# A change to a kernel

A Trainium2 kernel in raw Bass. Each change is traced through the code before it is run; then its result is given, and at the end why.

## The inputs

From the reference program:

~~~python
kernel_name = 'mk_xattn_ffn_d4_seqx_r8_80b630'
~~~

The reference program's inputs, by name, type and shape:

~~~text
x: float32 [16, 256, 128]
ctx_1024: float32 [16, 1601, 128]
mask_SxS_bc0: bool [256, 256]
mask_Bx1xSxS2_ik1: int32 [16, 1, 256, 1601]
L0_xattn_Wq: float32 [128, 128]
L0_xattn_bq: float32 [128]
L0_xattn_Wk: float32 [128, 128]
L0_xattn_bk: float32 [128]
L0_xattn_Wv: float32 [128, 128]
L0_xattn_bv: float32 [128]
L0_xattn_Wo: float32 [128, 128]
L0_xattn_bo: float32 [128]
L0_ffn_rhs: float32 [128, 128]
L1_xattn_Wq: float32 [128, 128]
L1_xattn_Wk: float32 [128, 128]
L1_xattn_Wv: float32 [128, 128]
L1_xattn_hist_W: float32 [128, 256]
L1_xattn_hist_b: float32 [256]
L1_xattn_hist_ln_g: float32 [256]
L1_xattn_hist_ln_b: float32 [256]
L1_xattn_ctx_W1: float32 [256, 64]
L1_xattn_ctx_b1: float32 [64]
L1_xattn_ctx_W2: float32 [64, 1]
L1_xattn_ctx_b2: float32 [1]
L1_xattn_kg_W1: float32 [256, 128]
L1_xattn_kg_b1: float32 [128]
L1_xattn_kg_ln_g: float32 [128]
L1_xattn_kg_ln_b: float32 [128]
L1_xattn_kg_W2: float32 [128, 144]
L1_xattn_kg_b2: float32 [144]
L1_xattn_proj_W: float32 [128, 128]
L1_xattn_proj_b: float32 [128]
L1_ffn_Wr: float32 [128, 8]
L1_ffn_br: float32 [8]
L1_ffn_W1: float32 [8, 128, 512]
L1_ffn_b1: float32 [8, 512]
L1_ffn_W2: float32 [8, 512, 128]
L1_ffn_b2: float32 [8, 128]
L2_xattn_Wq: float32 [128, 128]
L2_xattn_bq: float32 [128]
L2_xattn_Wk: float32 [128, 128]
L2_xattn_bk: float32 [128]
L2_ffn_Wr: float32 [8, 128]
L2_ffn_W1: float32 [8, 128, 512]
L2_ffn_W2: float32 [8, 512, 128]
L3_xattn_Wq: float32 [128, 128]
L3_xattn_bq: float32 [128]
L3_xattn_Wk: float32 [128, 128]
L3_xattn_bk: float32 [128]
L3_xattn_Wv: float32 [128, 128]
L3_xattn_bv: float32 [128]
L3_xattn_Wo: float32 [128, 128]
L3_xattn_bo: float32 [128]
L3_ffn_w1: float32 [512, 128]
L3_ffn_conv_w: float32 [512, 1, 3]
L3_ffn_conv_b: float32 [512]
L3_ffn_w2: float32 [128, 512]
~~~

## The kernel

This version passes the check below. Parts that the changes do not touch are left out, as marked.

~~~python
from contextlib import ExitStack
import concourse.bass as bass
from concourse import mybir
F32 = mybir.dt.float32
BF16 = mybir.dt.bfloat16
I32 = mybir.dt.int32
U8 = mybir.dt.uint8
ACT = mybir.ActivationFunctionType
ALU = mybir.AluOpType
AX = mybir.AxisListType
P = 128
B, S, D = 16, 256, 128
# ... lines 13 to 23 left out
NTERM = 6
# ... lines 25 to 43 left out
def wait(engine, sem, count):
    if count.r is None and count.c <= 0:
        return
    engine.wait_ge(sem, count.v)
def own_wait(engine, sem, count, passed):
    wait(engine, sem, count)
    if count.r is not None:
        engine.sem_inc(passed, 1)
# ... lines 52 to 180 left out
def head_operands_stage(nc, stage, XT, wq, bq, qs, parts=Q_PART):
    C = 512
    NC = TOK // C
    with Scope(nc, stage) as sc:
# ... lines 185 to 191 left out
        passed = sc.sem("passed")
# ... lines 193 to 196 left out
        def _(sp):
# ... lines 198 to 200 left out
            with sp.Fori(0, NC // 2) as c2:
                for u in range(2):
# ... lines 203 to 205 left out
                    for t in range(NTERM):
                        sp.dma_start(qs[:, t, bass.ts(c, C)], part[parts[t]][:, u, :]).then_inc(stored[u], 16)
            for u in range(2):
                sp.wait_ge(stored[u], 16 * NTERM * NC // 2)
# ... lines 210 to 234 left out
        def _(dve):
            def split(c, u):
# ... lines 237 to 239 left out
                nc.vector.tensor_tensor(q[:, u, :], q[:, u, :], part[0][:, u, :], ALU.subtract).then_inc(step, 1)
# ... lines 241 to 243 left out
                nc.vector.tensor_tensor(part[2][:, u, :], q[:, u, :], part[1][:, u, :], ALU.subtract).then_inc(step, 1)
            for c in range(2):
                split(c, c)
            with dve.Fori(1, NC // 2) as c2:
                for u in range(2):
                    dve.wait_ge(stored[u], 16 * NTERM * c2)
                    split(c2 * 2 + u, u)
# ... lines 251 to 262 left out
PER_BATCH = {"turn_o": 4, "turn_on": 1, "out_proj": 1, "turn_max": 2, "k": 4, "v": 4}
class Step:
    def __init__(self, i, parity, fin=True, exp=True, top=True, prep=True):
        self.i, self.u = i, parity
        self.fin, self.exp, self.top, self.prep = fin, exp, top, prep
    def use(self, kind, n):
        if kind in ("turn_on", "out_proj") or (kind, n) == ("turn_o", 3):
            return self.fin, self.i - 1
        if kind == "turn_o" or (kind, n) == ("turn_max", 1):
            return self.exp, self.i
        if kind in ("v", "turn_max"):
            return self.top, self.i + 1
        return self.prep, self.i + 2
# ... lines 276 to 279 left out
        for at in range(slot - 1, -1, -1):
# ... lines 281 to 283 left out
def run_steps(engine, emit):
    def at(i):
        return Count(None, 0, i)
    emit(Step(at(-2), 0, fin=False, exp=False, top=False))
    emit(Step(at(-1), 1, fin=False, exp=False))
    emit(Step(at(0), 0, fin=False))
# ... lines 290 to 293 left out
    emit(Step(at(14), 0, prep=False))
    emit(Step(at(15), 1, prep=False, top=False))
    emit(Step(at(16), 0, prep=False, top=False, exp=False))
# ... lines 297 to 303 left out
def attention_stage(nc, stage, A, R, w, qs, ks, mrow, masked):
    SCALE = float(HD) ** -0.5
    X = R["X"]
    with Scope(nc, stage) as sc:
# ... lines 308 to 311 left out
        k32 = sc.sb("k32", [P, S2])
        kpart = [sc.sb(f"kpart{k}", [P, S2], BF16) for k in range(3)]
# ... lines 314 to 319 left out
        on = sc.sb("on", [P, QT, H, HD])
# ... lines 321 to 328 left out
        if masked:
# ... lines 330 to 338 left out
        cleared = sc.sem("cleared")
        ctx_loaded = [sc.sem(f"ctx_loaded{u}") for u in range(2)]
        full = {k: sc.sem(f"{k}_full") for k in PER_BATCH}
        done = {k: sc.sem(f"{k}_done") for k in PER_BATCH}
        split = sc.sem("split")
        ks_stored = sc.sem("ks_stored")
        kq_loaded = [[sc.sem(f"kq_loaded{u}{h}") for h in range(2)] for u in range(2)]
        top_full, top_done = sc.sem("top_full"), sc.sem("top_done")
        neg_done = sc.sem("neg_done")
        msplit = sc.sem("msplit")
        m_stored = sc.sem("m_stored")
        m_loaded = [sc.sem(f"m_loaded{h}") for h in range(2)]
        sc_full, exp_done, pv_done, o_done = (sc.sem(n) for n in ("sc_full", "exp_done", "pv_done", "o_done"))
        rl_done, xo_done, x_done = sc.sem("rl_done"), sc.sem("xo_done"), sc.sem("x_done")
        if masked:
            mb_loaded, mb_done, mt_loaded, mt_done = (
                sc.sem(n) for n in ("mb_loaded", "mb_done", "mt_loaded", "mt_done"))
        NDMA = 6
        o_cleared = sc.sem("o_cleared")
        passed, passed_v = sc.sem("passed"), sc.sem("passed_v")
        NCLEAR = 10
        block = sc.block()
        def count(kind, n, b):
            return b * PER_BATCH[kind] + (n + 1)
        @block.sync
        def _(sp):
            for dst, src in ((wk, "wk"), (wv, "wv"), (wo, "wo"), (bk, "bk"), (bv, "bv")):
                sp.dma_start(dst[:, :], w[src]).then_inc(w_loaded, 16)
            sp.dma_start(bo[:, :], w["bo"].partition_broadcast(P)).then_inc(w_loaded, 16)
            sp.wait_ge(cleared, NCLEAR)
            def load_half(b, u, half):
                pairs = slice(half * HALF, (half + 1) * HALF)
                for g in range(2):
                    rows = slice(64 * g, 64 * g + HD * NTERM)
                    k_src = ks[u].rearrange("(p g d) t n -> g (d t) p n", g=2, d=HD)[g]
                    sp.dma_start(K6[u][rows, pairs, :], k_src[:, pairs, :]).then_inc(kq_loaded[u][half], 16)
                    q_src = qs.rearrange("(p g d) t n -> g (d t) p n", g=2, d=HD)[g][:, pairs, bass.ts(b.v, S)]
                    for dst in (QM[u], QE[u]):
                        d = dst[rows, :, :].rearrange("r (p g) n -> r g p n", g=2)[:, g, pairs, :]
                        sp.dma_start(d, q_src).then_inc(kq_loaded[u][half], 16)
            def load_max(b, u, half):
                n = b * 2 + half
                own_wait(sp, msplit, n * 3 + 3, passed)
                for part, src in enumerate((mhi, mlo)):
                    sp.dma_start(mrow[half, part], src[:, :]).then_inc(m_stored, 16)
                own_wait(sp, m_stored, n * 32 + 32, passed)
                pairs = slice(half * HALF, (half + 1) * HALF)
                for g in range(2):
                    row = 64 * g + HD * NTERM
                    d = QE[u][row:row + 2, :, :].rearrange("r (p g) n -> r g p n", g=2)[:, g, pairs, :]
                    src = mrow[half].rearrange("a (g p q) n -> a g p (q n)", g=2, q=QT)[:, g]
                    sp.dma_start(d, src).then_inc(m_loaded[half], 16)
            def emit(s):
                if s.prep:
                    b = s.i + 2
                    own_wait(sp, full["v"], (b - 1) * 4, passed)
                    sp.dma_start(ctx[s.u][:, :], A["ctxT"][b.v]).then_inc(ctx_loaded[s.u], 16)
                if s.top:
                    b = s.i + 1
                    own_wait(sp, sc_full, s.i * NSLOT, passed)
                    load_half(b, 1 - s.u, 1)
                if s.exp:
                    load_max(s.i, s.u, 1)
                if s.prep:
                    b = s.i + 2
                    own_wait(sp, split, b * 4 + 4, passed)
                    own_wait(sp, kq_loaded[s.u][1], b.half() * (16 * NDMA), passed)
                    for t in range(NTERM):
                        sp.dma_start(ks[s.u][:, t, :], kpart[K_PART[t]][:, :]).then_inc(ks_stored, 16)
                    own_wait(sp, ks_stored, b * (16 * NTERM) + 16 * NTERM, passed)
                    own_wait(sp, sc_full, s.i * NSLOT + 2 * KT, passed)
                    load_half(b, s.u, 0)
                if s.top:
                    load_max(s.i + 1, 1 - s.u, 0)
            run_steps(sp, emit)
        @block.gpsimd
        def _(pool):
            for t in QM + QE:
                nc.gpsimd.memset(t[:, :, :], 0.0).then_inc(cleared, 1)
            for t in V:
                nc.gpsimd.memset(t[:, :, :, :], 1.0).then_inc(cleared, 1)
            pool.wait_ge(cleared, 6)
            for t in K6:
                for row in (32, 96):
                    nc.gpsimd.memset(t[row:row + 32, :, :], 1.0).then_inc(cleared, 1)
# ... lines 424 to 440 stand in the diff
                    view = mask_in[:, 0:6 * S].rearrange("p (t q) -> p t q", q=S)
                    for n in range(3):
                        src = A["maskT"][b.v]
                        if n < 2:
                            src = src[768 * n:768 * (n + 1), :].rearrange("(t p) q -> p t q", p=P)
                            into, dst, rows = view, MT[1 - s.u][:, 6 * n:6 * n + 6, :], P
                        else:
                            src = src[(KT - 1) * P:S2, :]
                            into, dst, rows = view[0:LAST, 0, :], MT[1 - s.u][0:LAST, KT - 1, :], LAST
                        if n:
                            own_wait(pool, mt_done, b * 3 + n, passed)
                        elif not (s.i.r is None and s.i.c == -1):
                            own_wait(pool, mb_done, b * 2 + 2, passed)
                        else:
                            pool.wait_ge(mb_done, 2)
                        pool.dma_start(into, src).then_inc(mt_loaded, 16)
                        own_wait(pool, mt_loaded, b * 48 + 16 * (n + 1), passed)
                        convert(dst, into, rows, mt_done)
                if masked and s.prep:
                    b = s.i + 2
                    own_wait(pool, top_done, (s.i + 1) * NCH, passed)
                    for n in range(QT):
                        if n:
                            own_wait(pool, mb_done, b * 2 + n, passed)
                        else:
                            own_wait(pool, mt_done, (s.i + 2) * 3, passed)
# ... lines 467 to 472 stand in the diff
            act.wait_ge(w_loaded, 6 * 16)
            act.wait_ge(cleared, NCLEAR)
            def exp(s, slot):
                t = slot % KT
                rows = rows_of(t)
                wait(act, sc_full, s.i * NSLOT + slot + 1)
                wait(act, pv_done, s.i * NSLOT + slot - 1)
                nc.scalar.activation(E[slot % 2][0:rows, :, :], sc_ps[slot % 2][0:rows, :, :], ACT.Exp,
                                     scale=SCALE).then_inc(exp_done, 1)
            def read_shared(s, kind, n):
                b = s.use(kind, n)[1]
                if kind == "k":
                    at, width = K_COLS[n]
                    wait(act, full["k"], count("k", n, b))
                    wait(act, split, b * 4)
                    nc.scalar.activation(k32[:, at:at + width], sh_ps[:, 0:width], ACT.Identity,
                                         bias=bk[:, 0:1]).then_inc(done["k"], 1)
                elif kind == "v":
                    wait(act, full["v"], count("v", n, b))
                    wait(act, pv_done, (b - 1) * NSLOT)
                    tiles, rows = (4, P) if n < 3 else (1, LAST)
                    nc.scalar.activation(
                        V[1 - s.u][0:rows, 4 * n:4 * n + tiles, :, 0:HD],
                        sh_ps[0:rows, 0:tiles * D].rearrange("p (t h d) -> p t h d", h=H, d=HD),
                        ACT.Copy).then_inc(done["v"], 1)
                elif kind == "turn_on":
                    wait(act, full["turn_on"], count("turn_on", 0, b))
                    nc.scalar.activation(oT[:, :], sh_ps[:, 0:S], ACT.Identity, bias=bv[:, 0:1])\
                        .then_inc(done["turn_on"], 1)
            def emit(s):
                for slot in range(NSLOT):
                    if s.exp:
                        exp(s, slot)
                    if slot and s.shared(slot - 1):
                        read_shared(s, *s.shared(slot - 1))
            run_steps(act, emit)
        @block.vector
        def _(dve):
            nc.vector.memset(o_ps[:, :], 0.0).then_inc(o_cleared, 1)
            dve.wait_ge(w_loaded, 6 * 16)
            def row_max(s, c):
                b = s.i + 1
                h, qt, at, col, j = chunk_place(c)
                wait(dve, top_full, b * NCH + c + 1)
                if masked:
                    if b.r is not None:
                        dve.sem_inc(passed_v, 1)
                    nc.vector.tensor_tensor_reduce(
                        out=junk[:, c % 2, :], in0=mx_ps[c % 2][:, 0:CH], in1=MB[1 - s.u][:, qt, at:at + CH],
                        scale=1.0, scalar=-3.0e38, op0=ALU.add, op1=ALU.max,
                        accum_out=mpart[:, col, j:j + 1]).then_inc(top_done, 1)
                else:
                    nc.vector.reduce_max(mpart[:, col, j:j + 1], mx_ps[c % 2][:, 0:CH], AX.X).then_inc(top_done, 1)
            def negate_max(b, half):
                wait(dve, top_done, b * NCH + (half + 1) * NCH // 2)
                wait(dve, full["turn_max"], count("turn_max", half, b - 1))
                nc.vector.tensor_reduce(negm[:, half, :], mpart[:, 16 * half:16 * half + 16, :], axis=AX.X,
                                        op=ALU.max, negate=True).then_inc(neg_done, 1)
            def copy_o(b, quad):
                wait(dve, pv_done, b * NSLOT + (quad + 1) * KT)
                wait(dve, full["turn_o"], b * 4 + quad)
                nc.vector.tensor_copy(osb[:, :], o_ps[:, 0:S]).then_inc(o_done, 1)
            def read_shared(s, kind, n):
                b = s.use(kind, n)[1]
                if kind == "turn_o":
                    wait(dve, full[kind], count(kind, n, b))
                    o = sh_ps[:, 0:QT * P].rearrange("p (q h r) -> p q h r", q=QT, h=4)
                    nc.vector.reciprocal(rl[:, :, :], o[:, :, :, HD]).then_inc(rl_done, 1)
                    wait(dve, rl_done, b * 4 + (n + 1))
                    if n == 0:
                        wait(dve, full["turn_on"], b)
                    nc.vector.tensor_tensor(on[:, :, 4 * n:4 * n + 4, :], o[:, :, :, 0:HD],
                                            rl[:, :, :].unsqueeze(3).broadcast_to([P, QT, 4, HD]),
                                            ALU.mult).then_inc(done[kind], 1)
                elif kind == "out_proj":
                    wait(dve, full[kind], count(kind, 0, b))
                    wait(dve, x_done, b)
                    xb = X[:, bass.ds((b * QT).v, QT), :]
                    nc.vector.tensor_tensor(xo[:, :, :], sh_ps[:, 0:QT * D].rearrange("p (q d) -> p q d", q=QT),
                                            xb, ALU.add).then_inc(done[kind], 1)
                    wait(dve, done[kind], count(kind, 0, b))
                    nc.vector.tensor_tensor(xb, xo[:, :, :], bo[:, :].unsqueeze(1).broadcast_to([P, QT, D]),
                                            ALU.add).then_inc(x_done, 1)
                elif kind == "turn_max":
                    m = b * 2 + n
                    wait(dve, full[kind], count(kind, n, b))
# ... lines 559 to 561 left out
                    nc.vector.tensor_tensor(mrest[:, :], sh_ps[0:16, 0:P], mhi[:, :], ALU.subtract)\
# ... lines 563 to 566 left out
                    dve.sem_inc(done[kind], 1)
            def emit(s):
                for slot in range(NSLOT):
                    quad, t = divmod(slot, KT)
                    if s.top:
                        if masked and slot == 0:
                            wait(dve, mb_done, (s.i + 1) * 2 + 2)
                        for c in chunks_of(slot):
                            row_max(s, c)
                    if t == 0:
                        if quad == 0 and s.fin:
                            copy_o(s.i - 1, 3)
                        if quad > 0 and s.exp:
                            copy_o(s.i, quad - 1)
                    if slot == 3 and s.exp:
# ... lines 582 to 588 left out
        def _(pe):
            pe.wait_ge(w_loaded, 6 * 16)
            pe.wait_ge(cleared, NCLEAR)
            pe.wait_ge(o_cleared, 1)
            def scores(s, slot):
# ... lines 594 to 596 left out
                for e in range(2):
                    pair = 2 * quad + e
                    out = sc_ps[slot % 2][0:rows, e, :]
                    last = nc.tensor.matmul(out, K6[s.u][:, pair, t * P:t * P + rows],
                                            QE[s.u][:, 2 * pair:2 * pair + 2, :].rearrange("p h q -> p (h q)"),
                                            start=True, stop=not masked)
                    if masked:
# ... lines 604 to 624 left out
            def use_shared(s, slot, kind, n):
                b = s.use(kind, n)[1]
                (pk, pn), pb = s.before(slot)
                wait(pe, done[pk], count(pk, pn, pb))
# ... lines 629 to 656 left out
            def emit(s):
                for slot in range(NSLOT):
                    chunks = list(chunks_of(slot)) if s.top else []
                    if s.exp:
                        if slot == 0:
                            wait(pe, m_loaded[0], s.i * 32 + 32)
                            wait(pe, done["v"], s.i * 4 + 4)
                            if masked:
# ... lines 665 to 670 left out
                    for n, c in enumerate(chunks):
                        if c == NCH // 2:
                            wait(pe, kq_loaded[1 - s.u][1], ((s.i + 1).half() + 1) * (16 * NDMA))
                        if n == len(chunks) - 1 and s.exp and slot:
                            product(s, slot - 1)
                        top_scores(s, c)
                    if not chunks and s.exp and slot:
# ... lines 678 to 680 left out
                if s.exp:
# ... lines 682 to 819 left out
def top1_router_stage(nc, stage, A, R, XT, coef):
    X = R["X"]
    with Scope(nc, stage) as sc:
# ... lines 823 to 871 left out
        def _(dve):
# ... lines 873 to 883 left out
            link(nc.vector.tensor_tensor(lg[:, :, :], lg[:, :, :], top[:, :].unsqueeze(2).broadcast_to(shape), ALU.subtract))
# ... lines 885 to 896 left out
def top2_router_stage(nc, stage, A, R, XT, coef):
    SHARE = 2 * TOK // NE
    with Scope(nc, stage) as sc:
# ... lines 900 to 902 left out
        before = sc.sb("before", [P, P])
# ... lines 904 to 907 left out
        at = [sc.sb(f"at{k}", [P, NT]) for k in range(2)]
# ... lines 909 to 946 left out
        def _(dve):
# ... lines 948 to 966 left out
            tt(gap[:, :], top[1][:, :], top[0][:, :], ALU.subtract)
# ... lines 968 to 990 left out
            for k in range(2):
# ... lines 992 to 996 left out
                tt(tmp[:, :, :], over[:, :, 0:NE], over[:, :, 1:NE + 1], ALU.subtract)
# ... lines 998 to 1000 left out
def expert_ffn_stage(nc, stage, R, XT, coef, W1, W2, b1, func):
# ... lines 1002 to 1005 left out
    with Scope(nc, stage) as sc:
# ... lines 1007 to 1015 left out
        passed = sc.sem("passed")
        block = sc.block()
        @block.sync
        def _(sp):
# ... lines 1020 to 1026 left out
            with sp.Fori(0, NE // 2 - 1) as r:
                for v in range(2):
                    own_wait(sp, product, Count(r, 2 * NC, (v + 1) * NC + 1), passed)
# ... lines 1030 to 1276 left out
def wide_attention_stage(nc, stage, A, R, XT):
# ... lines 1278 to 1281 left out
    with Scope(nc, stage) as sc:
# ... lines 1283 to 1300 left out
        proj, proj_kept, scored, maxed, negated, expd, turned, kept_a, kept_v, summed, recip, added, passed = (
            sc.sem(n) for n in ("proj", "proj_kept", "scored", "maxed", "negated", "expd", "turned", "kept_a",
                                "kept_v", "summed", "recip", "added", "passed"))
# ... lines 1304 to 1311 left out
        def _(sp):
# ... lines 1313 to 1318 left out
            def emit(b, u, nxt, after):
                if nxt:
                    own_wait(sp, summed, b * 2, passed)
                    context_rows_dma(nc, sp, rows[1 - u], A["ctx"][(b + 1).v], r_loaded[1 - u])
                if after:
                    own_wait(sp, proj, (b + 1) * NPROJ, passed)
# ... lines 1325 to 1387 left out
        def _(act):
# ... lines 1389 to 1397 left out
            def exp(n, qt):
                wait(act, negated, n * 2 + 2)
                for j, (at, width) in enumerate(K_COLS):
                    nc.scalar.activation(E[qt][:, at:at + width], s_ps[j][:, 0:width], ACT.Exp, scale=SCALE,
                                         bias=negm[:, qt, 1:2]).then_inc(expd, 1)
            def emit(b, u, nxt, after):
                for qt in range(QT):
# ... lines 1405 to 1415 left out
                    if qt == 0 or nxt:
                        exp(n + 1, 1 - qt)
# ... lines 1418 to 1421 left out
            exp(first, 0)
# ... lines 1423 to 1455 left out
def history_kernels_stage(nc, stage, A, R, taps):
# ... lines 1457 to 1461 left out
    with Scope(nc, stage) as sc:
# ... lines 1463 to 1500 left out
        weighed, aw_kept, pmax, allmax, negmax, exped, summed, pooled, cc_kept, passed, stored = (
            sc.sem(n) for n in ("weighed", "aw_kept", "pmax", "allmax", "negmax", "exped", "summed", "pooled",
                                "cc_kept", "passed", "stored"))
# ... lines 1504 to 1520 left out
        def _(sp):
# ... lines 1522 to 1533 left out
            def emit(b, u, prev, cur, nxt):
                if nxt and not (b.r is None and b.c == B - 2):
                    own_wait(sp, projected, b * NF + NF, passed)
# ... lines 1537 to 1541 left out
        NW = 14 * 16
        @block.gpsimd
        def _(pool):
            nc.gpsimd.memset(ones[:, :], 1.0).then_inc(made, 1)
            nc.gpsimd.memset(eps[:, :], LN_EPS).then_inc(made, 1)
            nc.gpsimd.memset(aw[:, :, :], -BIG).then_inc(made, 1)
            def emit(b, u, prev, cur, nxt):
                for g in range(NG if cur else 1):
                    if cur:
                        tiles, rows = group(g)
                        own_wait(pool, centred, b * NG + (g + 1), passed)
                        if g == 0:
                            own_wait(pool, scaled, b + 1, passed)
                        g_rows = pre[u][0:rows, tiles[0]:tiles[-1] + 1, :]
                        shape = [rows, len(tiles), C]
                        nc.gpsimd.tensor_tensor(g_rows, g_rows, rstd[0:rows, u, tiles[0]:tiles[-1] + 1]
                                                .unsqueeze(2).broadcast_to(shape), ALU.mult).then_inc(divided, 1)
                        own_wait(pool, divided, b * NG + (g + 1), passed)
                        nc.gpsimd.tensor_tensor(g_rows, g_rows, hbeta[0:rows, :].unsqueeze(1).broadcast_to(shape),
                                                ALU.add).then_inc(normed, 1)
                    if g == min(1, NG * cur) and prev:
                        p = b - 1
                        own_wait(pool, pmax, p + 1, passed)
                        nc.gpsimd.partition_all_reduce(amax[:, 1 - u, 1:2], amax[:, 1 - u, 0:1], channels=P,
                                                       reduce_op=bass.bass_isa.ReduceOp.max).then_inc(allmax, 1)
            run(pool, emit)
        @block.tensor
        def _(pe):
            pe.wait_ge(w_loaded, NW)
            pe.wait_ge(made, 3)
            def fill(b, u, f):
                if f == 0:
                    wait(pe, c_loaded[u], b.half() * 16 + 16)
                wait(pe, biased, b * NF + (f if f == 0 else f - 1))
                for t in range(2 * f, min(2 * f + 2, KT)):
                    rows = rows_of(t)
                    last = nc.tensor.matmul(h_ps[f % 2][0:rows, t % 2, :], ctxT[u][:, t * P:t * P + rows], hw[:, :],
                                            start=True, stop=True)
                last.then_inc(projected, 1)
            def turn(b, u, g):
                tiles, rows = group(g)
                wait(pe, eh_done, b * NG + (g + 1))
                wait(pe, kept, b * NG + g)
                for half in range(2):
                    for t in tiles:
                        last = nc.tensor.transpose(t_ps[half][:, (t % 4) * P:(t % 4) * P + rows],
                                                   eh[u][0:rows, t, half * P:(half + 1) * P],
                                                   R["ident"][0:rows, 0:rows])
                last.then_inc(turned, 1)
            def mix(b, g):
                width = 4 * P if g < NG - 1 else LAST
                wait(pe, kept, b * NG + (g + 1))
                wait(pe, h1_done, b * NG + g)
                for half in range(2):
                    last = nc.tensor.matmul(w_ps[0:C4, 0:width], w1[:, half, :], ehT[g % 2][:, half, 0:width],
                                            start=(half == 0), stop=(half == 1))
                last.then_inc(mixed, 1)
            def weigh(b, g):
                tiles, rows = group(g)
                wait(pe, h1_done, b * NG + (g + 1))
                if g == 0:
                    wait(pe, aw_kept, b)
                for t in tiles:
                    k = (t % 4) * P
                    last = nc.tensor.matmul(aw_ps[0:rows, t:t + 1], h1T[:, k:k + rows], w2[:, :],
                                            start=True, stop=True)
                if g == NG - 1:
                    last.then_inc(weighed, 1)
            def emit(b, u, prev, cur, nxt):
                for g in range(NG if cur else 1):
                    if nxt:
                        for f in fills_behind(g)[:2]:
                            fill(b + 1, 1 - u, f)
                    if cur:
                        turn(b, u, g)
                    before = (b - 1, NG - 1) if g == 0 else (b, g - 1)
                    if g or prev:
                        mix(*before)
                    if nxt:
                        for f in fills_behind(g)[2:]:
# ... lines 1622 to 1628 stand in the diff
            def pool_rows(p, u):
                nc.tensor.matmul(cc_ps[:, 2:3], ones[:, :], esum[:, u, 0:1], start=True, stop=True)
                for half in range(2):
                    for t in range(KT):
                        rows = rows_of(t)
                        last = nc.tensor.matmul(cc_ps[:, half:half + 1], eh[u][0:rows, t, half * P:(half + 1) * P],
                                                e[0:rows, u, t:t + 1], start=(t == 0), stop=(t == KT - 1))
                last.then_inc(pooled, 1)
            first = Count(None, 0, 0)
            for f in range(NF):
                fill(first, 0, f)
            run(pe, emit)
            pe.wait_ge(cc_kept, B)
            for half in range(2):
                last = nc.tensor.matmul(w_ps[0:B, 0:D], cc[:, half, :], kw1[:, half, :],
                                        start=(half == 0), stop=(half == 1))
            last.then_inc(mlp, 1)
            pe.wait_ge(act_mlp, 2)
            nc.tensor.transpose(t_ps[0][:, 0:B], g1[:, :], R["ident"][0:B, 0:B]).then_inc(mlp, 1)
            pe.wait_ge(mstep, 7)
            nc.tensor.matmul(w_ps[0:B, 0:H * 9], gT[:, :], kw2[:, :], start=True, stop=True).then_inc(mlp, 1)
        @block.scalar
        def _(act):
            act.wait_ge(made, 3)
            act.wait_ge(w_loaded, NW)
            def root(b, u):
                wait(act, aggr, b * KT + KT)
                nc.scalar.activation(sd[:, u, :], mv[u][:, :, 1], ACT.Sqrt, bias=eps[:, 0:1]).then_inc(rooted, 1)
            def exp(b, u):
                wait(act, negmax, b + 1)
                nc.scalar.activation(e[:, u, :], aw[:, u, :], ACT.Exp, bias=amax[:, u, 2:3]).then_inc(e_done, 1)
            def gelu(b, u, g):
                tiles, rows = group(g)
                wait(act, normed, b * NG + (g + 1))
                if g == 0:
                    wait(act, pooled, b - 1)
                nc.scalar.activation(eh[u][0:rows, tiles[0]:tiles[-1] + 1, :],
                                     pre[u][0:rows, tiles[0]:tiles[-1] + 1, :], ACT.Gelu).then_inc(eh_done, 1)
            def keep(b, g):
                width = 4 * P if g < NG - 1 else LAST
                wait(act, turned, b * NG + (g + 1))
                wait(act, mixed, b * NG + (g - 1))
                nc.scalar.activation(ehT[g % 2][:, 0, 0:width], t_ps[0][:, 0:width], ACT.Copy)
                nc.scalar.activation(ehT[g % 2][:, 1, 0:width], t_ps[1][:, 0:width], ACT.Copy).then_inc(kept, 1)
            def mixed_gelu(b, g):
                width = 4 * P if g < NG - 1 else LAST
                wait(act, mixed, b * NG + (g + 1))
                nc.scalar.activation(h1T[:, 0:width], w_ps[0:C4, 0:width], ACT.Gelu, bias=b1[:, 0:1])\
                  .then_inc(h1_done, 1)
            def emit(b, u, prev, cur, nxt):
                if cur:
                    gelu(b, u, 0)
                    gelu(b, u, 1)
                for g in range(NG if cur else 1):
                    if cur:
                        keep(b, g)
# ... lines 1685 to 1694 stand in the diff
            run(act, emit)
            act.wait_ge(mstep, 3)
            nc.scalar.activation(kmv[:, 2:3], kmv[:, 1:2], ACT.Sqrt, bias=eps[0:B, 0:1]).then_inc(act_mlp, 1)
            act.wait_ge(mstep, 6)
            nc.scalar.activation(g1[:, :], g1[:, :], ACT.Gelu).then_inc(act_mlp, 1)
            act.wait_ge(mstep, 10)
            nc.scalar.activation(kp[:, :, :], kp[:, :, :], ACT.Exp).then_inc(act_mlp, 1)
        @block.vector
        def _(dve):
            dve.wait_ge(w_loaded, NW)
            dve.wait_ge(made, 3)
            def add_bias(b, u, f):
                tiles = range(2 * f, min(2 * f + 2, KT))
                rows = rows_of(tiles[-1])
                wait(dve, projected, b * NF + (f + 1))
                dst = pre[u][0:rows, tiles[0]:tiles[-1] + 1, :]
                nc.vector.tensor_tensor(dst, h_ps[f % 2][0:rows, 0:len(tiles), :],
                                        hb[0:rows, :].unsqueeze(1).broadcast_to([rows, len(tiles), C]),
                                        ALU.add).then_inc(biased, 1)
                wait(dve, biased, b * NF + (f + 1))
                for t in tiles:
                    nc.vector.bn_stats(st[u][0:rows, t, :], pre[u][0:rows, t, :]).then_inc(stats, 1)
            def aggregate(b, u):
                wait(dve, stats, b * KT + KT)
                dve.sem_inc(passed_v, 1)
                for t in range(KT):
                    nc.vector.bn_aggr(mv[u][0:rows_of(t), t, :], st[u][0:rows_of(t), t, :]).then_inc(aggr, 1)
            def keep_pool(p, u):
                wait(dve, pooled, p + 1)
                nc.vector.reciprocal(esum[:, u, 1:2], cc_ps[:, 2:3]).then_inc(summed, 1)
                wait(dve, summed, p + 1)
                nc.vector.tensor_scalar(cc[:, :, bass.ds(p.v, 1)].rearrange("p a b -> p (a b)"), cc_ps[:, 0:2],
                                        esum[:, u, 1:2], None, ALU.mult).then_inc(cc_kept, 1)
            def centre(b, u, g):
                tiles, rows = group(g)
                if g == 0:
                    wait(dve, aggr, b * KT + KT)
                for t in tiles:
                    last = nc.vector.scalar_tensor_tensor(
                        out=pre[u][0:rows, t, :], in0=pre[u][0:rows, t, :], scalar=mv[u][0:rows, t, 0:1],
                        in1=hg[0:rows, :], op0=ALU.subtract, op1=ALU.mult)
                last.then_inc(centred, 1)
            def invert(b, u):
                wait(dve, rooted, b + 1)
                nc.vector.reciprocal(rstd[:, u, :], sd[:, u, :]).then_inc(scaled, 1)
            def keep_weights(b, u):
                wait(dve, weighed, b + 1)
                nc.vector.tensor_scalar(aw[:, u, 0:KT - 1], aw_ps[:, 0:KT - 1], b2[:, 0:1], None, ALU.add)
                nc.vector.tensor_scalar(aw[0:LAST, u, KT - 1:KT], aw_ps[0:LAST, KT - 1:KT], b2[0:LAST, 0:1], None,
                                        ALU.add).then_inc(aw_kept, 1)
                wait(dve, aw_kept, b + 1)
                nc.vector.reduce_max(amax[:, u, 0:1], aw[:, u, :], AX.X).then_inc(pmax, 1)
            def negate(b, u):
                wait(dve, allmax, b + 1)
                nc.vector.tensor_scalar(amax[:, u, 2:3], amax[:, u, 1:2], -1.0, None, ALU.mult).then_inc(negmax, 1)
            def sum_exp(b, u):
                wait(dve, e_done, b + 1)
                nc.vector.reduce_sum(esum[:, u, 0:1], e[:, u, :], AX.X).then_inc(exped, 1)
            def emit(b, u, prev, cur, nxt):
                for g in range(NG if cur else 1):
                    if g == 0 and prev and not cur:
                        keep_weights(b - 1, 1 - u)
                    if (g == 1 or not cur) and prev:
                        negate(b - 1, 1 - u)
                    if g == 1 and not (b.r is None and b.c < 2):
                        keep_pool(b - 2, u)
                    if nxt:
                        for f in fills_behind(g):
                            add_bias(b + 1, 1 - u, f)
                    if cur and g + 2 < NG:
# ... lines 1765 to 1770 stand in the diff
                    centre(b + 1, 1 - u, 1)
# ... lines 1772 to 1778 stand in the diff
            dve.wait_ge(mvset, 2)
            first = Count(None, 0, 0)
            for f in range(NF):
                add_bias(first, 0, f)
            aggregate(first, 0)
            centre(first, 0, 0)
            centre(first, 0, 1)
            invert(first, 0)
            run(dve, emit)
            keep_pool(Count(None, 0, B - 1), (B - 1) % 2)
            links = [0]
            def link(ins):
                links[0] += 1
                ins.then_inc(mstep, 1)
                dve.wait_ge(mstep, links[0])
            dve.wait_ge(mlp, 1)
            link(nc.vector.tensor_tensor(g1[:, :], w_ps[0:B, 0:D], kb1[:, :], ALU.add))
            link(nc.vector.bn_stats(kst[:, :], g1[:, :]))
            link(nc.vector.bn_aggr(kmv[:, 0:2], kst[:, :]))
            dve.wait_ge(act_mlp, 1)
            link(nc.vector.reciprocal(kmv[:, 3:4], kmv[:, 2:3]))
            link(nc.vector.scalar_tensor_tensor(out=g1[:, :], in0=g1[:, :], scalar=kmv[:, 0:1], in1=kg[:, :],
                                                op0=ALU.subtract, op1=ALU.mult))
            link(nc.vector.scalar_tensor_tensor(out=g1[:, :], in0=g1[:, :], scalar=kmv[:, 3:4], in1=kbeta[:, :],
                                                op0=ALU.mult, op1=ALU.add))
            dve.wait_ge(mlp, 2)
            link(nc.vector.tensor_copy(gT[:, :], t_ps[0][:, 0:B]))
            dve.wait_ge(mlp, 3)
            flat = kp[:, :, :].rearrange("b h k -> b (h k)")
            link(nc.vector.tensor_tensor(flat, w_ps[0:B, 0:H * 9], kb2[:, :], ALU.add))
            link(nc.vector.tensor_reduce(kmax[:, 0, :], kp[:, :, :], axis=AX.X, op=ALU.max))
            link(nc.vector.tensor_tensor(kp[:, :, :], kp[:, :, :], kmax[:, 0, :].unsqueeze(2).broadcast_to([B, H, 9]),
                                         ALU.subtract))
            dve.wait_ge(act_mlp, 3)
            link(nc.vector.reduce_sum(kmax[:, 1, :], kp[:, :, :], AX.X))
            link(nc.vector.reciprocal(kmax[:, 2, :], kmax[:, 1, :]))
            link(nc.vector.memset(rows0[:, :, :], 0.0))
            k4 = kp[:, :, :].rearrange("b h (i j) -> b h i j", i=3)
            r4 = rows0[:, :, :].rearrange("b (h i) w -> b h i w", i=3)
            for j in range(3):
                link(nc.vector.tensor_tensor(r4[:, :, :, P - 1 + j:P + j], k4[:, :, :, 2 - j:3 - j],
                                             kmax[:, 2, :].unsqueeze(2).unsqueeze(3).broadcast_to([B, H, 3, 1]),
                                             ALU.mult))
            dve.sem_inc(rows_done, 1)
def head_values_stage(nc, stage, XT, w, V):
    G = 4
    with Scope(nc, stage) as sc:
        wv = sc.sb("wv", [D, D])
        ps = [sc.ps(f"ps{u}", [P, G * D]) for u in range(2)]
        w_loaded, ones_set, product, kept = (sc.sem(n) for n in ("w_loaded", "ones_set", "product", "kept"))
        block = sc.block()
        @block.sync
        def _(sp):
            sp.dma_start(wv[:, :], w).then_inc(w_loaded, 16)
        @block.gpsimd
        def _(pool):
            nc.gpsimd.memset(V[:, :, :, :], 1.0).then_inc(ones_set, 1)
        @block.tensor
        def _(pe):
            pe.wait_ge(w_loaded, 16)
            for g in range(NT // G):
                if g >= 2:
                    pe.wait_ge(kept, g - 1)
                for k in range(G):
                    n = g * G + k
                    last = nc.tensor.matmul(ps[g % 2][:, k * D:(k + 1) * D], XT[:, n * P:(n + 1) * P], wv[:, :],
                                            start=True, stop=True)
                last.then_inc(product, 1)
        @block.scalar
        def _(act):
            act.wait_ge(ones_set, 1)
            for g in range(NT // G):
                act.wait_ge(product, g + 1)
                nc.scalar.activation(V[:, g * G:(g + 1) * G, :, 0:HD],
                                     ps[g % 2][:, :].rearrange("p (t h d) -> p t h d", h=H, d=HD),
                                     ACT.Copy).then_inc(kept, 1)
BAND = P + 2
def conv_attention_stage(nc, stage, A, R, V, qs, ks, taps):
    SCALE = float(HD) ** -0.5
    X = R["X"]
    QP = S + 2
    NSLOTS = 4
    with Scope(nc, stage) as sc:
# ... lines 1862 to 1874 left out
        on = sc.sb("on", [P, QT, H, HD])
# ... lines 1876 to 1882 left out
        w_loaded, cleared, masks = (sc.sem(n) for n in ("w_loaded", "cleared", "masks"))
        kq_loaded = [sc.sem(f"kq_loaded{u}") for u in range(2)]
        band_loaded = [sc.sem(f"band_loaded{k}") for k in range(NSLOTS)]
        scored, masked, convolved, added, negated, exped, turned, kept, weighted = (
            sc.sem(n) for n in ("scored", "masked", "convolved", "added", "negated", "exped", "turned", "kept",
                                "weighted"))
        inverted, o_read, o_turned, o_kept, projected, summed, x_done, passed, passed_v = (
            sc.sem(n) for n in ("inverted", "o_read", "o_turned", "o_kept", "projected", "summed", "x_done",
                                "passed", "passed_v"))
        block = sc.block()
        NCLEAR = 6
# ... lines 1894 to 1900 left out
        def _(sp):
# ... lines 1902 to 1904 left out
            sp.wait_ge(cleared, NCLEAR)
            def load_kq(b, u):
                for g in range(2):
                    rows = slice(64 * g, 64 * g + HD * NTERM)
# ... lines 1909 to 1921 left out
            def emit(b, u, start, end):
                if not end:
                    own_wait(sp, scored, b * NPAIR, passed)
                    load_kq(b + 1, 1 - u)
                for j in range(NPAIR):
                    ahead = j + NSLOTS - 1
                    if ahead < NPAIR or not end:
                        own_wait(sp, convolved, b * H + 2 * j, passed)
# ... lines 1930 to 1932 left out
        def _(pool):
            for t in K6 + Q6:
                nc.gpsimd.memset(t[:, :, :], 0.0).then_inc(cleared, 1)
            for t in A0:
                nc.gpsimd.memset(t[:, :, :, :], 0.0).then_inc(cleared, 1)
        @block.tensor
        def _(pe):
            pe.wait_ge(w_loaded, 4 * 16)
            pe.wait_ge(cleared, NCLEAR)
            def scores(b, u, j):
                if j == 0:
                    wait(pe, kq_loaded[u], b.half() * 64 + 64)
                wait(pe, masked, (b * NPAIR + j) * QT)
# ... lines 1946 to 1949 left out
            def convolve(b, h):
                j, g = divmod(h, 2)
                n = b * H + h
                wait(pe, masked, (b * NPAIR + (j + 1)) * QT)
# ... lines 1954 to 2027 left out
        def _(act):
            def exp(b, h):
                n = b * H + h
                wait(act, negated, n + 1)
                for q in range(QT):
                    last = nc.scalar.activation(E[h % 2][:, q, :], E[h % 2][:, q, :], ACT.Exp,
                                                bias=negm[:, h % 2, q:q + 1])
                last.then_inc(exped, 1)
# ... lines 2036 to 2044 left out
            def emit(b, u, start, end):
                for h in range(H):
# ... lines 2047 to 2050 left out
                    exp(b, h)
# ... lines 2052 to 2058 left out
        def _(dve):
            dve.wait_ge(w_loaded, 4 * 16)
            dve.wait_ge(cleared, NCLEAR)
# ... lines 2062 to 2064 left out
            def mask(b, j):
                m = b * NPAIR + j
                wait(dve, scored, m + 1)
                for k in range(QT):
                    nc.vector.scalar_tensor_tensor(
                        out=A0[j % 2][:, :, k, 1:S + 1], in0=qk_ps[k][:, :, :], scalar=SCALE,
                        in1=keepT[:, k, :].unsqueeze(1).broadcast_to([P, 2, S]),
                        op0=ALU.mult, op1=ALU.mult).then_inc(masked, 1)
# ... lines 2073 to 2124 left out
def cross_attention_layer(nc, name, A, R, masked):
    qs = scratch(nc, f"{name}_qs", [P, NTERM, TOK], BF16)
    ks = [scratch(nc, f"{name}_ks{u}", [P, NTERM, S2], BF16) for u in range(2)]
# ... lines 2128 to 2133 left out
    attention_stage(nc, f"{name}_at", A, R, w, qs, ks, mrow, masked)
def conv_attention_layer(nc, name, A, R):
    taps = scratch(nc, f"{name}_taps", [B, H, 3, 2 * P + 2], F32)
    qs = scratch(nc, f"{name}_qs", [P, NTERM, TOK], BF16)
    ks = scratch(nc, f"{name}_ks", [P, NTERM, TOK], BF16)
# ... lines 2139 to 2148 left out
def build_program(nc, A, out):
    with ExitStack() as stack:
# ... lines 2151 to 2154 left out
        cross_attention_layer(nc, "L0", A, R, masked=False)
# ... lines 2156 to 2174 left out
        cross_attention_layer(nc, "L3", A, R, masked=True)
# ... lines 2176 to 2184 left out
    I = {k: np.asarray(v) for k, v in inputs.items()}
# ... lines 2186 to 2220 left out
~~~

## The check

Each version is built for the chip and then run in the instruction-level simulator with its race detector on. The run must end, and the outputs must be finite and agree with the reference within bounds. A version can fail by a data race, a semaphore race, a deadlock, NaN or inf, wrong values, a read of memory that it has not written, or a refusal by the build. The simulator fills memory that was never written with NaN and refuses most reads of bytes that still belong to an earlier tile. The race detector takes semaphore waits and drains, with what follows from them, as order. Queue order serves between TensorE's matmuls and transposes, except in the row-tile case below; on another engine it does not order a compute instruction's write after an earlier compute instruction's read, whatever the distance. It also counts as data races, when nothing orders them, two engines on one PSUM bank and 32-partition quadrant, reads included; two matmuls from different row tiles of one tiling mode into one bank and quadrant; and two Pool instructions in which different Q7 cores both read or both write the same 16 partitions, the cores being counted from each operand's start partition. A wait on an engine's compute instruction covers its earlier compute instructions. Most reads of SBUF or PSUM bytes last written under another tensor's name are refused, padding included.

## Change 1, to the kernel above

~~~diff
--- before.py
+++ after.py
@@ -424,17 +424,6 @@
             def convert(dst, cols, rows, sem):
                 nc.gpsimd.tensor_scalar(dst, cols[0:rows], 0.0, -BIG, ALU.is_equal, ALU.mult).then_inc(sem, 1)
             def emit(s):
-                if s.prep:
-                    b = s.i + 2
-                    own_wait(pool, done["k"], count("k", 3, b), passed)
-                    own_wait(pool, ks_stored, b * (16 * NTERM), passed)
-                    nc.gpsimd.tensor_copy(kpart[0][:, :], k32[:, :]).then_inc(split, 1)
-                    own_wait(pool, split, b * 4 + 1, passed)
-                    nc.gpsimd.tensor_tensor(k32[:, :], k32[:, :], kpart[0][:, :], ALU.subtract).then_inc(split, 1)
-                    own_wait(pool, split, b * 4 + 2, passed)
-                    nc.gpsimd.tensor_copy(kpart[1][:, :], k32[:, :]).then_inc(split, 1)
-                    own_wait(pool, split, b * 4 + 3, passed)
-                    nc.gpsimd.tensor_tensor(kpart[2][:, :], k32[:, :], kpart[1][:, :], ALU.subtract).then_inc(split, 1)
                 if masked and s.top:
                     b = s.i + 1
                     own_wait(pool, sc_full, s.i * NSLOT, passed)
@@ -467,6 +456,17 @@
                         pool.dma_start(mask_in[:, :], A["mask"][b.v, n * P:(n + 1) * P, :]).then_inc(mb_loaded, 16)
                         own_wait(pool, mb_loaded, b * 32 + 16 * (n + 1), passed)
                         convert(MB[s.u][:, n, :], mask_in, P, mb_done)
+                if s.prep:
+                    b = s.i + 2
+                    own_wait(pool, done["k"], count("k", 3, b), passed)
+                    own_wait(pool, ks_stored, b * (16 * NTERM), passed)
+                    nc.gpsimd.tensor_copy(kpart[0][:, :], k32[:, :]).then_inc(split, 1)
+                    own_wait(pool, split, b * 4 + 1, passed)
+                    nc.gpsimd.tensor_tensor(k32[:, :], k32[:, :], kpart[0][:, :], ALU.subtract).then_inc(split, 1)
+                    own_wait(pool, split, b * 4 + 2, passed)
+                    nc.gpsimd.tensor_copy(kpart[1][:, :], k32[:, :]).then_inc(split, 1)
+                    own_wait(pool, split, b * 4 + 3, passed)
+                    nc.gpsimd.tensor_tensor(kpart[2][:, :], k32[:, :], kpart[1][:, :], ALU.subtract).then_inc(split, 1)
             run_steps(pool, emit)
         @block.scalar
         def _(act):
@@ -1622,7 +1622,8 @@
                             fill(b + 1, 1 - u, f)
                     if g or prev:
                         weigh(*before)
-                if prev:
+                    if not prev or (cur and g != 2):
+                        continue
                     wait(pe, exped, b)
                     wait(pe, cc_kept, b - 1)
                     pool_rows(b - 1, 1 - u)
@@ -1685,10 +1686,10 @@
                     if g or prev:
                         mixed_gelu(*((b - 1, NG - 1) if g == 0 else (b, g - 1)))
                     if not cur or g == 1:
+                        if prev:
+                            exp(b - 1, 1 - u)
                         if nxt:
                             root(b + 1, 1 - u)
-                        if prev:
-                            exp(b - 1, 1 - u)
                     if cur and g + 2 < NG:
                         gelu(b, u, g + 2)
             root(Count(None, 0, 0), 0)
@@ -1765,6 +1766,8 @@
                         centre(b, u, g + 2)
                     if g == 0 and prev and cur:
                         keep_weights(b - 1, 1 - u)
+                    if g == 2 and prev:
+                        sum_exp(b - 1, 1 - u)
                 if nxt:
                     aggregate(b + 1, 1 - u)
                     centre(b + 1, 1 - u, 0)
@@ -1772,7 +1775,6 @@
                     invert(b + 1, 1 - u)
                 if not cur:
                     keep_pool(b - 2, u)
-                if prev:
                     sum_exp(b - 1, 1 - u)
             for u in range(2):
                 nc.vector.memset(mv[u][:, :, :], 1.0).then_inc(mvset, 1)
~~~

### Trace

1. Hunks.
- H1/H2, attention Pool: the K split (`k32`, `kpart`, `split`, `done["k"]`, `ks_stored`) moves from the start of `emit` to its end, behind the two mask blocks.
- H3, history PE: `pool_rows(b-1)` with its `exped` and `cc_kept` waits moves into the g loop, at g=2 (g=0 when not `cur`); `cc_ps`, `esum`, `e`, `eh`.
- H4, ACT: `exp(b-1)` now precedes `root(b+1)`.
- H5/H6, DVE: `sum_exp(b-1)` moves to g=2, and stays at the tail only when not `cur`.

2. H1/H2 with `masked=False` (L0): both mask blocks are skipped, so the order is unchanged. Only L3 is affected.

3. L3, step -2 (prep only, b=0): Pool waits `top_done` ≥ -NCH (skipped) and `mt_done` ≥ 0 (skipped), loads and converts `MB[0]` (`mb_done`=2), then splits K(0), `split`=4. No new dependence.

4. Step -1 (top and prep): Pool waits `sc_full` ≥ -NSLOT (skipped), does MT for b=0 (`mt_done`=3), then `own_wait(pool, top_done, 0)` (skipped), `mt_done` ≥ 3 (met). It converts `MB[1]`, then splits K(1) after `done["k"]` ≥ 8. `split` reaches 8. This step closes.

5. Step 0 (exp, top, prep; u=0, b=2). Pool now waits `top_done` ≥ (0+1)·NCH before the split of K(2). DVE `row_max` in step i handles b=i+1 and increments `top_done` once per chunk. Step -1 handles b=0 and brings it to NCH. So the wait needs only step -1's chunks, not step 0's. In general Pool at step i needs `top_done` ≥ (i+1)·NCH, which is complete at the end of DVE step i-1. Likewise `sc_full` ≥ i·NSLOT is the end of PE step i-1.

6. Does step i-1 of PE or DVE need the split of step i? That split, K(i+2), feeds SP's `own_wait(sp, split, b*4+4)` in step i. Behind it come the `ks` store, `load_half(b,u,0)` and `load_max(i+1,1-u,0)`. PE waits `m_loaded[0]` ≥ (i+1)·32+32 only at step i+1. Half 1 of b=i, needed by top chunks in step i-1, is loaded in SP step i-1, before that step's split wait. ACT's `wait(act, split, b*4)` in step i needs the split of step i-1. Step i-1 therefore depends only on splits from steps ≤ i-1, with no cycle.

7. The converse: DVE step i slot 0 waits `mb_done` ≥ (i+1)·2+2, from Pool step i-1, which now arrives earlier. MT of step i also comes earlier, guarded by its own `sc_full` wait, and MB by `top_done`. `mask_in` reuse is chained by `mb_done` and `mt_done`. Step 0 MT n=0 needs `mb_done` ≥ 4, met after step -1. The split shares no buffer with `convert`, and its internal waits move intact. The last prep is step 13 (b=15): `top_done` ≥ 14·NCH comes from DVE step 12; `split` ends at 64.

8. H3, number of groups. NG's definition is left out. In attention the context has 4+4+4+1 tiles, so KT=13, and `width = 4*P if g < NG-1 else LAST` gives NG=4. g=2 exists. Each step with `prev` runs `pool_rows` once, so `pooled` still ends at 16.

9. Deadlock question at g=2 of step b. PE waits `exped` ≥ b. DVE's `sum_exp(b-1)` at g=2 waits `e_done` ≥ b. ACT's exp at g=1 waits `negmax` ≥ b, from DVE at g=1. That needs `allmax` from Pool g=1, then `pmax` from DVE g=0, then `weighed` from PE g=0. Ahead of `sum_exp`, DVE's g=2 `add_bias` needs fills that PE issues before the `exped` wait in g=2. ACT ahead of exp needs `keep(b,1)` and `mixed_gelu(b,0)`, both PE g=1. Pool's g=1 needs `centred` ≥ 4b+2 from the previous DVE tail. `cc_kept` ≥ b-1 comes from `keep_pool(b-2)` at DVE g=1. Every producer sits at or before g=2, so the chain resolves.

10. Races from H3 and H5.
- `esum[:,1-u,0:1]` is read by PE after the `exped` wait.
- `sum_exp(b-1)` overwrites what `pool_rows(b-3)` read. DVE waited `pooled` ≥ b-2 in `keep_pool(b-3)` during step b-1, which covers it.
- `cc_ps` is written after `cc_kept` ≥ b-1, which follows both DVE reads of it.
- `eh[1-u]` rewrite is guarded by `wait(act, pooled, b - 1)`.
- `exp(b-1)` overwrites `e`, read by `pool_rows(b-3)`. ACT's `gelu(b,u,0)` already waited `pooled` ≥ b-1, and that PE work followed `exped`, covering `sum_exp(b-3)` too.

11. H4: did exp lean on root's `wait(act, aggr, (b+1)*KT+KT)`? Exp's inputs `aw` and `amax` are covered by `negmax`, behind `aw_kept`, `pmax` and `allmax`. Root at g=1 needs all of `aggregate(b+1)`, which DVE issues at the tail of step b, after `sum_exp(b-1)`. With exp first, `e_done` arrives without it. ACT then blocks in root, holding `gelu(b,u,3)`, `keep(b,2)` and `mixed_gelu(b,1)`.

12. Does that block reach step 9's chain? PE g=2 issues `turn(b,2)`, which needs `eh_done` ≥ 4b+3 from ACT g=0 and `kept` ≥ 4b+2, both before root. `mix(b,1)` is also met. But `weigh(b,1)` waits `h1_done` ≥ 4b+2, from `mixed_gelu(b,1)` at ACT g=2, behind root. That dependence exists in the passing code as well, where the remaining fills must still reach `aggregate`. PE g=3 `turn(b,3)` needs `gelu(b,3)`, behind root, so any fills `[2:]` at g=3 would already hang; `[:2]` at g=3 follows `weigh(b,1)` and would hang too. All NF fills therefore lie at g ≤ 2, ahead of `weigh`. `fills_behind` is left out. DVE's `sum_exp` needs only exp, then `aggregate` proceeds and releases root.

13. Final step (b=16, not `cur`): g=0 runs exp(15), `keep_pool(14)`, `sum_exp(15)`. PE needs `exped` ≥ 16 and `cc_kept` ≥ 15, both produced. At step 0 `prev` is false and nothing runs.

14. No fault was found. The riskiest new access is the earlier `exp` write of `e`, closed by `wait(act, pooled, b - 1)`; the near cycle through root is broken by H4. The version is expected to pass.

Verdict before the run: it passes the check (chance of passing: 82 in 100).

### Result

The version failed with a data race.

~~~text
RaceCondition: Serialization hazard (Pool instruction with Q7 core 0 writing SBUF partitions 32-47 then Pool instruction with Q7 core 2 writing SBUF partitions 32-47): the earlier instruction is Pool instruction #309 and engine Pool is only synchronized with Pool instructions through #306 when the current instruction issues; two Q7 cores both reading, or both writing, the same 16 SBUF partitions at the same time can corrupt data and hang the Pool engine (seen on trn2 hardware). Make the Pool engine wait for the earlier instruction's completion before it issues the current one.
Earlier instruction:
I-24103 :  PL Memset out=[dt.bfloat16@L3_at_K61_set+409856:[[12808, 32], [1, 12808]]] mode=Const constant=16256  update:S[L3_at_cleared]++1
Current instruction:
I-24107 :  PL TensorScalarPtr wait:S[L3_at_mb_loaded]>=16 out=[dt.bfloat16@L3_at_MB0_set:[[3202, 128], [1, 1601]]] in=[dt.int32@L3_at_mask_in_set:[[1601, 128], [1, 1601]], 0, -1267650600228229400000000000000] op0=AluOpType.is_equal reverse0=False op1=AluOpType.mult reverse1=False apply_transpose=False is_tensor_scalar_addr=False is_scalar_tensor_tensor=False is_tensor_tensor_scan=False negate_second_output=False  update:S[L3_at_mb_done]++1
~~~

## Trying a fix

The earlier instruction, #309, is a `cleared` memset of `K6[1]`: offset 409856 / 12808 gives start partition 32, so core 0 writes partitions 32-47. The current one is step -2's first `convert` into `MB[0]`, starting at partition 0, so core 2 writes 32-47. Pool has waited through #306, the sixth memset, by `pool.wait_ge(cleared, 6)`; four `K6` memsets follow. Formerly the split came first, and its `done["k"]` wait reached back, through ACT's `act.wait_ge(cleared, NCLEAR)`, to all ten. Moving the split behind the mask blocks leaves `convert` only its `mb_loaded` wait, which follows no memset; trace step 3 missed this lost order. A repair can make Pool wait for all ten before any `convert`. Directly behind the memsets this covers both `K6` tensors and leaves the moved split in place.

~~~diff
--- before.py
+++ after.py
@@ -422,4 +422,5 @@
                 for row in (32, 96):
                     nc.gpsimd.memset(t[row:row + 32, :, :], 1.0).then_inc(cleared, 1)
+            pool.wait_ge(cleared, NCLEAR)
             def convert(dst, cols, rows, sem):
                 nc.gpsimd.tensor_scalar(dst, cols[0:rows], 0.0, -BIG, ALU.is_equal, ALU.mult).then_inc(sem, 1)
~~~

The count is 4 for `QM + QE`, 2 for `V` and 4 for `K6`, equal to `NCLEAR` = 10. All ten increments come from Pool instructions issued before the new wait, so it can neither deadlock nor meet a later increment. Every `convert` then follows every memset, and the later full-height Pool instructions start at partition 0 alike. The remaining risk is a second fault hidden behind this one in the masked stage or later, since left-out lines cannot be checked. Chance of passing: 89 in 100.

The patched version passed the check.

The pass confirms that the `cleared` wait removes the reported hazard and that the check finds no second fault behind it; the patched version was not run on a chip. The words "which follows no memset" in the try go too far: the mask DMA is issued behind `pool.wait_ge(cleared, 6)`, so `mb_loaded` follows the first six memsets, but none of the four on `K6`. It is a cure: Pool waits for real completions, and the split stays moved. Pool can no longer issue the first mask DMA while the `K6` memsets finish. In L0 the wait adds no order to the work in `emit`, since the first wait there, on `done["k"]`, already follows all ten. No run tested the history hunks alone.

## Why change 1 failed

The check's rule counts Q7 cores from each operand's start partition, so two writes to different tensors conflict when different cores write the same 16 partitions and nothing orders the two instructions.

The message reports corruption and hangs seen on trn2. The Trainium skill's GPSIMD Engine Reference confirms that consecutive Pool instructions are no barrier between cores.

The trace in hindsight. Step 3 went wrong. It saw both leading waits skipped in step -2 and closed with "No new dependence". It asked only whether the move added a wait that could deadlock, not which order the old first wait had supplied. No step looked at the Pool instructions ahead of `emit`.

The printed code showed it: a wait for six stands before four more memsets that start at partitions 32 and 96, `NCLEAR = 10`, and the check states the Q7 core rule.

Step 7's "The split shares no buffer with `convert`, and its internal waits move intact" holds as written, but as a proof of safety it assumed that a Pool hazard needs shared bytes, and that the split's waits protected only the split. Step 14's "No fault was found" follows from both. The semaphore counts in steps 4 to 7 recount correctly; the patched version left them alone.

To carry over. When a block moves later on the Pool queue, find the instruction that now runs first on the first trip and check what orders it after the prologue, including order that the moved block's waits brought in through another engine. Two Pool instructions in which different cores, counted from each operand's start partition, both read or both write the same 16 partitions need a wait or other order between them, even when the tensors differ.
